# A change to a kernel

A Trainium2 kernel in raw Bass. Each change is traced through the code before it is run; then its result is given, and at the end why.

## The inputs

The reference program's inputs, by name, type and shape:

~~~text
x: float32 [3125, 128]
src: int32 [100000]
dst: int32 [100000]
edge_type_8: int32 [100000]
edge_weight1: float32 [100000, 1]
L0_gnn_W1l: float32 [128, 128]
L0_gnn_b1: float32 [128]
L0_gnn_W1r: float32 [128, 128]
L0_gnn_W2l: float32 [128, 128]
L0_gnn_b2: float32 [128]
L0_gnn_W2r: float32 [128, 128]
L1_gnn_q_w0: float32 [128, 128]
L1_gnn_q_b0: float32 [128]
L1_gnn_k_w0: float32 [128, 128]
L1_gnn_k_b0: float32 [128]
L1_gnn_v_w0: float32 [128, 128]
L1_gnn_v_b0: float32 [128]
L1_gnn_s_w0: float32 [128, 128]
L1_gnn_s_b0: float32 [128]
L1_gnn_q_w1: float32 [128, 128]
L1_gnn_q_b1: float32 [128]
L1_gnn_k_w1: float32 [128, 128]
L1_gnn_k_b1: float32 [128]
L1_gnn_v_w1: float32 [128, 128]
L1_gnn_v_b1: float32 [128]
L1_gnn_s_w1: float32 [128, 128]
L1_gnn_s_b1: float32 [128]
L2_gnn_Wq: float32 [128, 128]
L2_gnn_bq: float32 [128]
L2_gnn_Wk: float32 [128, 128]
L2_gnn_bk: float32 [128]
L2_gnn_Wv: float32 [128, 128]
L2_gnn_bv: float32 [128]
L2_gnn_Wo: float32 [128, 128]
L2_gnn_bo: float32 [128]
L2_gnn_edge_bias: float32 [8, 8]
L2_gnn_W1: float32 [128, 128]
L2_gnn_b1: float32 [128]
L2_gnn_W2: float32 [128, 128]
L2_gnn_b2: float32 [128]
L2_gnn_g1: float32 [128]
L2_gnn_be1: float32 [128]
L2_gnn_g2: float32 [128]
L2_gnn_be2: float32 [128]
L3_gnn_W1: float32 [128, 128]
L3_gnn_b1: float32 [128]
L3_gnn_W2: float32 [128, 128]
L3_gnn_b2: float32 [128]
~~~

## The kernel

This version passes the check below. Parts that the changes do not touch are left out, as marked.

~~~python
from contextlib import ExitStack
import concourse.bass as bass
from concourse import mybir
F32 = mybir.dt.float32
BF16 = mybir.dt.bfloat16
F8 = mybir.dt.float8e4
I32 = mybir.dt.int32
U8 = mybir.dt.uint8
ALU = mybir.AluOpType
ACT = mybir.ActivationFunctionType
AX = mybir.AxisListType
P = 128
N = 3125
E = 100000
D = 128
HEADS = 8
CH = D // HEADS
TYPES = 8
NB = 25
# ... lines 20 to 24 left out
GROUPS = 56
RING = 3
# ... lines 27 to 29 left out
SEVERAL = 28
# ... lines 31 to 33 left out
PICK_FROM = 2
KEPT = 3
PICKED = (GROUPS - PICK_FROM) * KEPT
MADE = {0: [0, 1], 1: [2]}
# ... lines 38 to 43 left out
STEPS = GROUP * GROUPS
# ... lines 45 to 76 left out
def in_stages(phase, after=0):
# ... lines 78 to 82 left out
def out_last(phase, after=0):
# ... lines 84 to 88 left out
def ordered(phase, order, after=0):
# ... lines 90 to 93 left out
def job_plan():
    plan, at, done, by_vector, taken = {}, 0, [], [], {False: 0, True: 0}
    for phase, stages in PHASES.items():
        for stage, b in in_stages(phase):
            for name in stages[stage]:
# ... lines 99 to 101 left out
                plan[name, b] = (at, n)
# ... lines 103 to 106 left out
                at += n
    return plan, done, by_vector
def gnn_kernel(nc, A):
    JOB, TAKEN, BY_VECTOR = job_plan()
    MARK = {}
    NORM = {}
    def job_end(name, b):
        first, n = JOB[name, b]
        return TAKEN[first + n - 1]
    ctx = ExitStack()
    with ctx:
        def sb(name, shape, dt=F32):
            return ctx.enter_context(nc.sbuf_tensor(name, shape, dt))
        def sem(name):
            return ctx.enter_context(nc.semaphore(name))
# ... lines 122 to 133 left out
        kept_hots = dram("kept_hots", [(GROUPS - PICK_FROM) * KEPT, P, NB * P], F8)
# ... lines 135 to 143 left out
        work = sb("work", [P, 8192])
        XR = sb("XR", [P, NB, D])
        H = sb("H", [P, NB, D])
        KEEP = sb("KEEP", [P, NB * D])
        src_i = sb("src_i", [P, STEPS], I32)
        dst_i = sb("dst_i", [P, STEPS], I32)
        flags = sb("flags", [P, GROUPS, GROUP + 1])
        bias = sb("bias", [P, STEPS, HEADS])
        W = sb("W", [P, 20, D])
        brow3 = sb("brow3", [3, LINEAR, D], BF16)
        affine = sb("affine", [P, 4, D])
        ebias = sb("ebias", [P, TYPES, HEADS])
        ident = sb("ident", [P, P])
        upper = sb("upper", [HI, HI])
        ones_bf = sb("ones_bf", [3, P], BF16)
        lo_iota = sb("lo_iota", [P, LO])
        lo_iota_i = sb("lo_iota_i", [P, LO], I32)
        part_i = sb("part_i", [P, 1], I32)
        head_i = sb("head_i", [P, 1], I32)
        zero_bf = sb("zero_bf", [P, PAIR * LO], BF16)
        bias_row = sb("bias_row", [P, 4 * D])
        near_idx = sb("near_idx", [P, RING, 2, GROUP], I32)
        DECAY_AT = RING * GROUP * D
        decay_plain = arena[:, DECAY_AT:DECAY_AT + (GROUP + 1) * D]
        SOURCE_AT = DECAY_AT + (GROUP + 1) * D
        source_rows = arena[:, SOURCE_AT:SOURCE_AT + 4 * P].rearrange("p (b u e) -> p b u e", b=2, u=2)
        pick_tile = outs[:, (2 * GROUP + 1) * D:(2 * GROUP + 1) * D + 2 * P].bitcast(BF16).rearrange(
            "p (b u e) -> p b u e", b=2, u=2)
        TABLE_AT = WINDOW_AT + 2 * QROWS * D - 3 * NB * D // 2
        parts3 = arena[:, TABLE_AT:TABLE_AT + 3 * NB * D // 2].bitcast(BF16).rearrange(
# ... lines 174 to 180 stand in the diff
        next_on = sb("next_on", [P, GROUPS], U8)
        chunk_on = sb("chunk_on", [P, 2, SPANS], U8)
        chunk_i = sb("chunk_i", [P, SPANS], I32)
        chunk_bit = sb("chunk_bit", [P, 2, SPANS], I32)
        unsorted_i = sb("unsorted_i", [P, 1], I32)
        slow_i = sb("slow_i", [P, 1], I32)
        sort_half = sb("sort_half", [P, P])
        sort_below = sb("sort_below", [P, SEVERAL])
        row4 = sb("row4", [P, 4], I32)
        rank_one = sb("rank_one", [P, 1], I32)
        before = sb("before", [P, 1], I32)
        small = sb("small", [P, 16])
        whole = sb("whole", [P, P])
        fenceT = sb("fenceT", [P, P])
        carT = sb("carT", [P, 3, P])
        carE = sb("carE", [P, 2, P])
        tails = sb("tails", [P, 3, D])
        contT = sb("contT", [P, P])
        contF = sb("contF", [P, P])
        head = sb("head", [P, AW])
        head_w = sb("head_w", [P, 3, HEADS])
        deg_sb = sb("deg_sb", [HI, LO])
        end_sb = sb("end_sb", [HI, LO])
        hist_tmp = sb("hist_tmp", [HI, LO])
        hist_pairs = sb("hist_pairs", [PAIR * HI, PAIR * LO])
        info = sb("info", [P, 5, NB])
        last_i = sb("last_i", [P, NB], I32)
        bn_st = sb("bn_st", [P, NB, 6])
        mean_var = sb("mean_var", [P, NB, 2])
        var = sb("var", [P, NB])
# ... lines 211 to 226 left out
        aT = work[:, 0:NODES]
        T2 = work[:, NB * D:2 * NB * D].rearrange("p (i f) -> p i f", f=D)
# ... lines 229 to 231 left out
            return last_rows[:, 0:NB * w].rearrange("p (i f) -> p i f", f=w)
        dstf, bound, rank, column_no, later, equal = (work[:, i * STEPS:(i + 1) * STEPS] for i in range(6))
        rank_i = bound.bitcast(I32)
        column_no_i = later.bitcast(I32)
        part_less_i = rank[:, 0:P].bitcast(I32)
        below = arena[:, 0:SEVERAL * STEPS // 4].bitcast(U8).rearrange("p (a t) -> p a t", a=SEVERAL)
        other_i = arena[:, 7 * STEPS:8 * STEPS].bitcast(I32)
        other = arena[:, 8 * STEPS:9 * STEPS]
        edges_back = arena[:, 0:4 * STEPS].bitcast(I32).rearrange("p (t c) -> p t c", c=4)
        MORE_AT = NB * P + STEPS + GROUP * TYPES * (1 + HEADS)
        bias_flat = bias[:, :, :].rearrange("p t h -> p (t h)")
        brow = bias_flat[0:1, NB * P:NB * P + 17 * D].rearrange("p (i f) -> p i f", f=D)
        ROWS_AT = NB * P + 17 * D
        hot_lo = bias_flat[:, ROWS_AT:ROWS_AT + GROUP * LO].bitcast(BF16).rearrange("p (b j n) -> p b j n", b=2, j=GROUP)
        LOW_AT = NB * P + STEPS
        brow_low = work[0:1, LOW_AT:LOW_AT + LINEAR * D].bitcast(BF16).rearrange("p (a i f) -> p a i f", a=2, f=D)
        brow_rest = work[0:1, LOW_AT + LINEAR * D:LOW_AT + 2 * LINEAR * D].rearrange("p (i f) -> p i f", f=D)
        GD, GS = GROUP * D, (GROUP + 1) * D
        far_q = {k: (KEEP[:, 0:GD] if k == 4 else H[:, 0:GROUP, :].rearrange("p j f -> p (j f)"))
                 .rearrange("p (j f) -> p j f", j=GROUP) for k in range(PASSES) if KINDS[k] == ATT}
        dB = [work[:, b * GS:(b + 1) * GS] for b in range(2)]
        OS = [work[:, (2 + b) * GS:(3 + b) * GS] for b in range(2)]
        lohi = work[:, 0:2 * STEPS].rearrange("p (a t) -> p a t", a=2)
        lohi_i = work[:, 2 * STEPS:4 * STEPS].bitcast(I32).rearrange("p (a t) -> p a t", a=2)
        typef = work[:, NB * P:NB * P + STEPS]
        type_i = work[:, 6 * STEPS:7 * STEPS].bitcast(I32)
        hot_ty = work[:, NB * P + STEPS:NB * P + STEPS + GROUP * TYPES].rearrange("p (j k) -> p j k", k=TYPES)
        bias_k = work[:, NB * P + STEPS + GROUP * TYPES:MORE_AT].rearrange(
            "p (j h k) -> p j h k", k=TYPES, h=HEADS)
        REST_AT = 2 * NB * D
# ... lines 262 to 274 stand in the diff
        def by_edge(a):
            return a.rearrange("p (f t) -> p t f", t=GROUP + 1)[:, 1:GROUP + 1, :]
        def column(a, t):
            return a.rearrange("p (f t) -> p f t", t=GROUP + 1)[:, :, t]
        banks_ps = ctx.enter_context(nc.psum_tensor("banks_ps", [P, 4 * 512], F32))
        bank = [banks_ps[:, b * 512:(b + 1) * 512] for b in range(4)]
        pair_ps = ctx.enter_context(nc.psum_tensor("pair_ps", [P, 4 * 512], F32))
        hist_ps, flag_ps = pair_ps[:, 0:512], pair_ps[:, 512:1024]
        iota_ps = flag_ps[:, 384:384 + LO]
        ebias_ps = flag_ps[:, 448:448 + HEADS * TYPES].rearrange("p (h k) -> p h k", k=TYPES)
        cin_ps, cout_ps = pair_ps[:, 1024:1536], pair_ps[:, 1536:2048]
        msg = banks_ps[:, 0:GS]
        prod = pair_ps[:, 0:GD].rearrange("p (j f) -> p j f", j=GROUP)
        next_q = pair_ps[:, GD:GS]
        pick_bank = [ps[:, 0:3 * D].rearrange("p (a f) -> p a f", a=3) for ps in (cin_ps, cout_ps, hist_ps)]
        LA = banks_ps[:, GS:GS + HEADS * (GROUP + 1)].rearrange("p (h t) -> p h t", h=HEADS)
        s_x = [sem(f"x_loaded{b}") for b in range(NBLK)]
        s_spare = sem("spare_rows_filled")
        s_edges = sem("edges_loaded")
        s_weights = sem("weights_loaded")
        s_parts = sem("bias_parts_laid")
        s_const = sem("constants_made")
        s_zero = sem("constants_cleared")
        s_before = sem("before_loaded")
        s_flagT = sem("flags_transposed")
        s_vec = sem("vec_done")
        s_pe = sem("pe_jobs")
        s_act = sem("act_jobs")
        s_evict = sem("projections_taken")
        s_brows = sem("bias_rows_stored")
# ... lines 305 to 311 left out
        s_begun = sem("first_window_seen")
        s_moved = sem("windows_moved_on")
        s_chunks = sem("query_chunks_stored")
        s_query = sem("edge_queries_landed")
        s_laid = sem("queries_laid")
        s_order = sem("order_checked")
        s_spilled = sem("unsorted_stored")
        s_other = sem("other_edges_loaded")
        s_rank = sem("rank_steps")
        s_row = sem("ranked_rows_laid")
        s_placed = sem("ranked_rows_stored")
        s_back = sem("sorted_edges_loaded")
        s_far = sem("far_windows_summed")
        s_on = sem("carried_on")
        s_store = [sem(f"rows_stored{o}") for o in range(OUT)]
        s_agg = sem("agg_groups")
        s_spread = sem("rows_spread")
        s_att = sem("att_steps")
        s_weigh = sem("weights_exped")
        s_rows = sem("att_rows_laid")
        s_hot = sem("hots_made")
        s_hist = sem("hist_groups")
        s_bias = sem("bias_steps")
        s_off = sem("offsets_summed")
        s_info = sem("node_info_stored")
        s_infold = sem("node_info_loaded")
        s_kvq = [sem(f"kvq_stored{i}") for i in range(QBUF)]
        s_turned = sem("pick_columns_turned")
        s_turned_sb = sem("pick_columns_laid")
        s_sources = sem("pick_sources_stored")
# ... lines 342 to 349 stand in the diff
        s_cin = sem("carry_turned")
        s_cexp = sem("carry_exps")
        s_cout = sem("carry_turned_back")
        s_head = sem("heads_landed")
        s_hexp = sem("head_exps")
        s_patch = sem("heads_stored")
        s_node = [sem(f"node_rows_landed{b}") for b in range(NBLK)]
        s_out = sem("output_stored")
        def uses(s, g=GROUPS):
# ... lines 359 to 366 stand in the diff
            return GROUP - 1 - u
        def pick_number(k, g, u):
            return (GROUPS - PICK_FROM) * sum(PICKS[j] for j in PICKS if j < k) + (g - PICK_FROM) * PICKS[k] + u
        def made_group(k, g):
            return (GROUPS - PICK_FROM) * sum(bool(made(j)) for j in range(k)) + g - PICK_FROM
        def made_number(k, g, i):
            return (GROUPS - PICK_FROM) * sum(len(made(j)) for j in range(k)) + (g - PICK_FROM) * len(made(k)) + i
        def source_loads(k, g):
            return 16 * ((GROUPS - PICK_FROM) // 2 * sum(bool(made(j)) for j in range(k)) + (g - PICK_FROM) // 2 + 1)
        def loads(k, g):
            return 16 * ((GROUPS - PICK_FROM) // 2 * sum(bool(kept(j)) for j in range(k)) + (g - PICK_FROM) // 2 + 1)
        land_count = {}
        so_far = [0] * RING
        for pass_k in range(PASSES):
            for group in range(GROUPS):
                so_far[group % RING] += 16 * (GROUP - picks(pass_k, group))
                land_count[pass_k, group] = so_far[group % RING]
        def landed(k, g):
            return land_count[k, g]
        def window_landed(k, span):
            return 16 * (att_number(k) * (SPANS // 2) + span // 2 + 1)
        def window_moved(k, g):
            return att_number(k) * (MOVES * SPANS) + g // SHARE * MOVES + 2 + g % SHARE
        def stored(k, g):
            return 16 * (k * (GROUPS // OUT + g % OUT) + g // OUT)
        def scanned(k, g):
            return sum(KINDS[j] != ATT for j in range(k)) * GROUPS + g + 1
        def per_att(k, each):
            return sum(each(j) for j in range(k) if KINDS[j] == ATT) * GROUPS
        A_STEPS = {k: 6 + (k == 4) for k in range(PASSES)}
        B_STEPS = 3
# ... lines 398 to 401 left out
        def after_a(k, g, i):
            first = A_STEPS[k] * g + B_STEPS * (g - 1)
            if isinstance(g, int) and g == 0:
                first = 0
            return first + att_base[k] + i
# ... lines 407 to 418 left out
        FIRST_BIAS = {2: "L1_gnn_k_b0", 3: "L1_gnn_k_b1", 4: "L2_gnn_bk"}
        AFFINE = ["L2_gnn_g1", "L2_gnn_be1", "L2_gnn_g2", "L2_gnn_be2"]
        wi = {n: i for i, n in enumerate(W_ORDER)}
        bi = {n: i for i, n in enumerate(B_ORDER)}
# ... lines 423 to 441 left out
        def _(v):
# ... lines 443 to 486 left out
            RANK_FIRST, RANK_EACH = 5, 2 + 3 * (STEPS // SEVERAL)
            def rank_edges():
# ... lines 489 to 496 left out
                with v.Fori(0, P) as j:
                    at = j * RANK_EACH + RANK_FIRST
                    v.wait_ge(s_other, j * 16 + 16)
                    counted(v.tensor_copy(other, other_i), at + 1)
                    counted(v.tensor_scalar(bound, dstf, sort_half[:, bass.ds(j, 1)], None, ALU.add), at + 2)
                    v.nop(nofuse=True)
                    wide = [P, SEVERAL, STEPS]
                    with v.Fori(0, STEPS // SEVERAL) as a:
                        mine = bass.ds(a * SEVERAL, SEVERAL)
                        n = at + a * 3 + 2
# ... lines 507 to 510 left out
                first = RANK_FIRST + P * RANK_EACH
                with v.Fori(0, STEPS) as t:
                    n = t * 3 + first
                    one = bass.ds(t, 1)
                    counted(v.tensor_scalar(later, column_no, column_no[:, one], None, ALU.is_gt), n + 1)
                    counted(v.scalar_tensor_tensor(equal, dstf, dstf[:, one], later, ALU.is_equal, ALU.mult), n + 2)
                    counted(v.tensor_tensor(rank, rank, equal, ALU.add), n + 3)
                first += 3 * STEPS
                counted(v.tensor_copy(rank_i, rank), first + 1)
# ... lines 520 to 532 left out
                counted(v.tensor_copy(type_i[:, :], edges_back[:, :, 2]), first + 2)
# ... lines 534 to 560 left out
            step(v.tensor_copy(dstf, dst_i[:, :]), "ordered")
            step(v.tensor_copy(tile_base[:, :], first_i[:, :]))
            step(v.tensor_copy(columns.rearrange("p (g u) -> p g u", u=KEPT),
                               src_i[:, :].rearrange("p (g j) -> p g j", j=GROUP)[:, PICK_FROM:GROUPS, GROUP - KEPT:GROUP]),
# ... lines 565 to 568 left out
            step(v.tensor_tensor(equal[:, 1:STEPS], dstf[:, 1:STEPS], dstf[:, 0:STEPS - 1], ALU.is_equal))
# ... lines 570 to 572 left out
            step(v.tensor_tensor(small[:, 1:2], dstf[:, 0:1], small[:, 0:1], ALU.is_equal))
            step(v.tensor_tensor(small[:, 2:3], dstf[:, 0:1], dstf[:, STEPS - 1:STEPS], ALU.is_equal))
# ... lines 575 to 577 left out
            step(v.tensor_tensor(typef, dstf, dstf[:, 0:1].to_broadcast([P, STEPS]), ALU.is_equal))
# ... lines 579 to 586 left out
            ahead = work[:, 5 * STEPS:6 * STEPS].rearrange("p (g j) -> p g j", j=SPAN)
# ... lines 588 to 595 left out
            step(v.tensor_scalar(next_on[:, 1:GROUPS], moved, 0.0, None, ALU.is_gt))
            firsts = dst_i[:, :].rearrange("p (a t) -> p a t", a=SPANS)[:, :, 0]
            step(v.tensor_single_scalar(chunk_i[:, :], firsts, CHUNK.bit_length() - 1, ALU.arith_shift_right))
            for i in range(2):
                step(v.tensor_single_scalar(chunk_bit[:, i, :], firsts, 2 >> i, ALU.bitwise_and))
            step(v.tensor_scalar(chunk_on[:, :, :], chunk_bit[:, :, :], 0.0, None, ALU.is_gt))
            step(v.tensor_scalar(small[:, 5:6], small[:, 5:6], 1.0, None, ALU.is_gt), "far")
            step(v.tensor_copy(lohi[:, :, :], lohi_i[:, :, :]))
            step(v.tensor_copy(lo_iota[:, :], lo_iota_i[:, :]))
            v.wait_ge(s_far, 1)
            step(v.tensor_copy(iota_ps, lo_iota[:, :]))
            def plain_group(k, g):
                ops = (ALU.mult, ALU.add) if KINDS[k] == SUM else (ALU.add, ALU.max)
                v.wait_ge(s_spread, scanned(k, g))
                v.tensor_tensor_scan(sums_plain, decay_plain, msg, 0.0, *ops).then_inc(s_agg, 1)
                if PICK_FROM <= g + 1 < GROUPS:
                    whole_rows(k, g + 1)
                if k == 0:
                    hots(g, 0)
                    hots(g, 1)
                if k == 1:
                    for part in range(3):
                        edge_bias(g, part)
                if made(k) and g + 3 < GROUPS:
                    one_hots(k, g + 3)
            def whole_rows(k, g):
                for u in range(PICKS[k]):
                    v.wait_ge(s_pick, pick_number(k, g, u) + 1)
                    v.tensor_reduce(ring_plain[:, g % RING, step_of(u), :], pick_bank[u].rearrange("p a f -> p f a"),
                                    AX.X, ALU.add).then_inc(s_whole, 1)
# ... lines 626 to 638 stand in the diff
                rest = bias_flat[:, 0:NB * D].rearrange("p (i f) -> p i f", f=D)
                step(v.tensor_copy(parts3[:, 0, :, :], H[:, :, :]))
                step(v.tensor_tensor(rest, H[:, :, :], parts3[:, 0, :, :], ALU.subtract))
                step(v.tensor_copy(parts3[:, 1, :, :], rest))
                step(v.tensor_tensor(rest, rest, parts3[:, 1, :, :], ALU.subtract))
                step(v.tensor_copy(parts3[:, 2, :, :], rest), f"parts{k}")
            def take_block_apart(k, b):
                b0, b1 = BLOCKS[b]
                if k == 5:
                    v.wait_ge(s_norm, 3 * NBLK + b + 1)
                else:
                    v.wait_ge(s_act, job_end("lin0" if k == 1 else "lin5", b))
                rows3 = H[:, b0:b1, :]
                rest = work[:, REST_AT:REST_AT + (b1 - b0) * D].rearrange("p (i f) -> p i f", f=D)
                step(v.tensor_copy(parts3[:, 0, b0:b1, :], rows3))
                step(v.tensor_tensor(rest, rows3, parts3[:, 0, b0:b1, :], ALU.subtract))
                step(v.tensor_copy(parts3[:, 1, b0:b1, :], rest))
                step(v.tensor_tensor(rest, rest, parts3[:, 1, b0:b1, :], ALU.subtract))
                step(v.tensor_copy(parts3[:, 2, b0:b1, :], rest), f"parts{k}")
            def begin_hots(k):
                if made(k):
                    v.wait_ge(s_table, table_count(k))
                    v.wait_ge(s_act, job_end(f"T_h{k}", NBLK - 1))
                    step(v.tensor_copy(tile_no, lo_iota[:, 1:NB + 1].unsqueeze(2).to_broadcast([P, NB, P])))
                    one_hots(k, PICK_FROM)
            def hots(g, part):
                b = g % 2
                first = g * GROUP
                if part == 0:
                    ready(s_hist, g)
                hot, width = ((hot_lo, LO), (hot_hi, HI))[part]
                v.tensor_tensor(hot[:, b, :, :],
                                lohi[:, part, first:first + GROUP].unsqueeze(2).to_broadcast([P, GROUP, width]),
                                iota_ps[:, 0:width].unsqueeze(1).to_broadcast([P, GROUP, width]),
                                ALU.is_equal).then_inc(s_hot, 1)
            def edge_bias(g, part):
                first = g * GROUP
                g3 = g * 3
                ready(s_bias, g3 + part)
                if part == 0:
                    v.tensor_tensor(hot_ty[:, :, :],
                                    typef[:, first:first + GROUP].unsqueeze(2).to_broadcast([P, GROUP, TYPES]),
                                    iota_ps[:, 0:TYPES].unsqueeze(1).to_broadcast([P, GROUP, TYPES]),
                                    ALU.is_equal).then_inc(s_bias, 1)
# ... lines 683 to 687 left out
                else:
                    v.tensor_reduce(bias[:, first:first + GROUP, :], bias_k, AX.X, ALU.add).then_inc(s_bias, 1)
            def part_a(k, g):
                s, b, first = g % RING, g % 2, g * GROUP
# ... lines 692 to 699 left out
                chain(v.copy_predicated(prod, late[:, first:first + GROUP].unsqueeze(2).to_broadcast(wide),
# ... lines 701 to 707 left out
                if k == 4:
                    chain(v.tensor_tensor(scores, scores, bias[:, first:first + GROUP, :], ALU.add))
# ... lines 710 to 717 left out
            def move_on(k, g):
                rows3, span = window[:, g // SHARE % 2, :, :], g // SHARE
                at = window_moved(k, g)
# ... lines 721 to 725 left out
                if g % SHARE == 0:
                    moved(2, SHARE + 2, chunk_on[:, 0, span:span + 1], at - 1)
                    moved(1, SHARE + 1, chunk_on[:, 1, span:span + 1], at)
                else:
                    moved(1, SHARE + 1 - g % SHARE, next_on[:, g:g + 1], at)
# ... lines 731 to 804 left out
            def finish_setup():
                v.wait_ge(s_far, 1)
                step(v.tensor_scalar(slow_i[:, :], flag_ps[:, 300:301], 0.0, None, ALU.is_gt))
                step(v.tensor_scalar(small[:, 6:7], flag_ps[:, 300:301], 0.0, None, ALU.is_equal))
                step(v.tensor_scalar(late[:, :], work[:, 5 * STEPS:6 * STEPS], 0.0, small[:, 6:7], ALU.is_gt, ALU.mult),
# ... lines 810 to 812 left out
                step(v.tensor_copy(whole[:, :], flag_ps[:, 0:P]))
                step(v.tensor_copy(contT[:, :], flag_ps[:, P:2 * P]))
                step(v.tensor_scalar(contF[:, :], contT[:, :], -1.0, -NEG, ALU.add, ALU.mult))
                step(v.tensor_scalar(fenceT[:, :], whole[:, :], -1.0, -NEG, ALU.add, ALU.mult))
                step(v.memset(LD[:, :, :, :], 0.0))
                step(v.memset(ones_bf[:, :], 1.0))
            def prepare_weights():
                v.wait_ge(s_weights, 16 * N_WEIGHTS)
                step(v.tensor_copy(ebias_ps, ebias[:, :, :].rearrange("p k h -> p h k")))
                for name in ("L1_gnn_q_w0", "L1_gnn_q_w1", "L2_gnn_Wq"):
                    step(v.tensor_scalar(W[:, wi[name], :], W[:, wi[name], :], SCALE, None, ALU.mult))
                for name in ("L1_gnn_q_b0", "L1_gnn_q_b1", "L2_gnn_bq"):
                    step(v.tensor_scalar(brow[:, bi[name], :], brow[:, bi[name], :], SCALE, None, ALU.mult))
                parts = brow3[0:1, :, :], brow_low[:, 0, :, :], brow_low[:, 1, :, :]
                rest = brow[:, 0:LINEAR, :]
                for i, part in enumerate(parts):
                    step(v.tensor_copy(part, rest), "biases")
                    if i < 2:
                        step(v.tensor_tensor(brow_rest, rest, part, ALU.subtract))
                        rest = brow_rest
            def run_pass(k):
                if KINDS[k] != ATT:
                    if k == 0:
                        take_apart(k)
                    begin_hots(k)
                    for g in range(GROUPS):
                        if k == 0 and g == GROUPS // 2:
                            finish_setup()
                        if k == 0 and g == GROUPS * 3 // 4:
                            prepare_weights()
# ... lines 843 to 849 stand in the diff
                    part_a(k, 0)
                    for g in range(GROUPS):
                        if g + 1 < GROUPS:
                            part_a(k, g + 1)
                        part_b(k, g)
                    b = (GROUPS - 1) % 2
                    step(v.tensor_copy(tails[:, 0, :], column(OS[b], GROUP)))
                    for i, a in ((1, MS), (2, LS)):
                        step(v.tensor_copy(tails[:, i, :].rearrange("p (h c) -> p h c", c=CH),
                                           a[:, (GROUPS - 1) % RING, :, GROUP].unsqueeze(2).to_broadcast([P, HEADS, CH])),
                             f"tails{k}")
            def fence_flags():
                step(v.tensor_scalar(flags[:, :, :], flags[:, :, :], -1.0, -NEG, ALU.add, ALU.mult), "fences")
            def degrees():
                v.wait_ge(s_hist, GROUPS + 2)
                step(v.tensor_copy(hist_pairs[:, :], hist_ps[0:PAIR * HI, 0:PAIR * LO]), "pairs")
                step(v.memset(MLS[:, :, :, :, :], 0.0))
                v.wait_ge(s_hist, GROUPS + 3)
                step(v.tensor_copy(deg_sb[:, :], hist_ps[0:HI, 256:256 + LO]))
                step(v.memset(hist_tmp[:, :], 1.0))
                step(v.tensor_tensor_scan(end_sb[:, :], hist_tmp[:, :], deg_sb[:, :], 0.0, ALU.mult, ALU.add),
                     "row_totals")
                v.wait_ge(s_off, 1)
                step(v.tensor_copy(small[0:HI, 4:5], flag_ps[0:HI, 256:257]))
                step(v.tensor_scalar(end_sb[:, :], end_sb[:, :], small[0:HI, 4:5], None, ALU.add), "info")
            deg, end, has, per_degree, tmp_n = (info[0:NP, i, :] for i in range(5))
            def node_tables():
                v.wait_ge(s_infold, 32)
                step(v.tensor_scalar(end, end, -1.0, 0.0, ALU.add, ALU.max))
                step(v.tensor_copy(last_i[0:NP, :], end), "last")
# ... lines 880 to 920 left out
            def clear_carries(k, name):
                v.wait_ge(s_evict, job_end(name, NBLK - 1))
                step(v.memset(banks_ps[:, :], 0.0))
                step(v.memset(work[:, 0:4 * GS], 0.0), f"cleared{k}")
# ... lines 925 to 1040 left out
        def _(act):
# ... lines 1042 to 1071 left out
            def stage_far(k, s, first):
                act.copy(near_idx[:, s, 0, :], src_i[:, bass.ds(first, GROUP)]).then_inc(s_idx, 1)
                act.activation(near_idx[:, s, 1, :], dst_i[:, bass.ds(first, GROUP)], ACT.Copy)\
# ... lines 1075 to 1081 left out
            def carry_on(s, to):
                act.activation(LA[:, :, 1:GROUP + 1], DE[:, to, 1, :, :], ACT.Exp).then_inc(s_weigh, 1)
                act.copy(LA[:, :, 0], LS[:, s, :, GROUP])
                act.copy(column(msg, 0), column(OS[1 - to], GROUP)).then_inc(s_on, 1)
            def lay_rows(k, s, b, g, store_done):
# ... lines 1087 to 1090 left out
                act.copy(out_att[:, b, :, D:AW].rearrange("p j (a h) -> p j a h", a=2),
                         MLS[:, s, :, :, 1:GROUP + 1].rearrange("p a h j -> p j a h")).then_inc(s_rows, 1)
                for j0, j1 in HALVES if isinstance(g, int) and g == GROUPS - 1 else [(0, GROUP)]:
                    act.copy(out_att[:, b, j0:j1, 0:D], by_edge(OS[b])[:, j0:j1, :]).then_inc(s_rows, 1)
            def lay_fences(b, g):
                act.copy(fences[:, b, :, :],
                         flags[:, bass.ds(g, 1), :].to_broadcast([P, HEADS, GROUP + 1]))
            def last_max(s, b, g):
                ins = act.copy(UA[:, b, 1, :, 0], MS[:, (s - 1) % RING, :, GROUP])
                if isinstance(g, int) and g == 0:
                    ins.then_inc(s_begun, 1)
            def lay_queries(k, s, b, g):
# ... lines 1103 to 1109 left out
                act.copy(next_q, rows3[:, 1, :])
                act.copy(prod, rows3[:, 0, :].unsqueeze(1).to_broadcast([P, GROUP, D])).then_inc(s_laid, 1)
            def lay_far(k, s, b, g):
# ... lines 1113 to 1115 left out
                act.copy(prod, far_q[k]).then_inc(s_laid, 1)
# ... lines 1117 to 1151 left out
                    lay_rows(k, g % RING, g % 2, g, stored(k, g))
                    if g + RING < GROUPS:
                        stage_far(k, g % RING, (g + RING) * GROUP)
            def run_pass(k):
                if KINDS[k] == ATT:
                    with act.If(slow > 0):
                        far_pass(k)
                    with act.Else():
                        near_pass(k)
                    return
                act.wait_ge(s_act, job_end({0: "T_h0", 1: "T_h1", 5: "up4", 6: "lin5"}[k], NBLK - 1))
                if k == 5:
                    act.wait_ge(s_evict, job_end("down4", NBLK - 1))
                if k == 0:
                    act.wait_ge(s_turned, 1)
                    act.copy(columns_turned, cin_ps[0:PICKED // 2, 0:2 * P].rearrange("p (a e) -> p a e", a=2))\
                        .then_inc(s_turned_sb, 1)
                if made(k):
                    number_tiles(k, PICK_FROM)
                for g in range(GROUPS + 1):
                    if g:
                        lay_sums(k, g - 1)
                    if g < GROUPS:
                        act.copy(decay_plain.rearrange("p (f t) -> p f t", t=GROUP + 1),
                                 flags[:, g, :].unsqueeze(1).to_broadcast([P, D, GROUP + 1]))
                        act.wait_ge(s_land[g % RING], landed(k, g))
                        if picks(k, g):
                            act.wait_ge(s_whole, pick_number(k, g, PICKS[k] - 1) + 1)
                        act.copy(by_edge(msg), ring_plain[:, g % RING, :, :])
                        act.copy(column(msg, 0), column(sums_plain, GROUP) if g else zero_bf[:, 0:D])\
# ... lines 1182 to 1189 stand in the diff
                    act.wait_ge(s_store[(g - 1) % OUT], stored(k, g - 1) + 16)
                elif k:
                    for o in range(OUT):
                        act.wait_ge(s_store[o], stored(k, o))
                for j0, j1 in HALVES if g == GROUPS - 1 else [(0, GROUP)]:
                    act.copy(out_plain[:, j0:j1, :], by_edge(sums_plain)[:, j0:j1, :]).then_inc(s_rows, 1)
            def number_tiles(k, g):
                n = len(made(k))
# ... lines 1198 to 1215 stand in the diff
                act.wait_ge(s_vec, MARK[f"head_in{k}"])
                act.activation(head_w[:, 1:3, :], head_w[:, 1:3, :], ACT.Exp).then_inc(s_hexp, 1)
            for stage, b in in_stages("start"):
                if stage == 0:
                    take_root("h0", b)
                elif stage == 1:
                    scale_rows("h0", b)
                else:
                    turned("T_h0", b, KEEP)
            act.wait_ge(s_vec, MARK["flags"])
            run_pass(0)
            for _, b in in_stages("right0"):
                laid("xw0", b, KN)
            for stage, b in in_stages("sage1"):
                if stage == 0:
                    turned("T_agg0", b, aT)
                elif stage == 1:
                    rectified_sum("lin0", b, H)
                else:
                    turned("T_h1", b, KEEP)
            run_pass(1)
            for _, b in in_stages("right1"):
                laid("xw1", b, KN)
            for stage, b in in_stages("sage2"):
                if stage == 0:
                    turned("T_agg1", b, aT)
                elif stage == 1:
                    rectified_sum("lin1", b, node_rows(1))
                elif stage == 2:
                    take_root("in2", b)
# ... lines 1246 to 1295 left out
        def _(pe):
# ... lines 1297 to 1344 left out
            def pick(k, g, it=None):
                for u in range(PICKS[k]):
# ... lines 1347 to 1350 left out
                    else:
                        await_count(s_onehot, made_number(k, g, made(k).index(u)) + 1, 2 * len(made(k)), it)
                        hot = hot_made[k, u, g % 2]
                    if g > PICK_FROM:
# ... lines 1355 to 1367 left out
            def pick_rows(k):
                pe.wait_ge(s_vec, MARK[f"parts{k}"])
                first = PICK_FROM
                for g in range(first, first + 2):
# ... lines 1372 to 1374 left out
                with pe.Fori(0, (GROUPS - first) // 2 - 1) as it:
                    for g in range(first + 2, first + 4):
# ... lines 1377 to 1492 left out
        def _(sp):
# ... lines 1494 to 1498 left out
            for b, (b0, b1) in enumerate(BLOCKS):
# ... lines 1500 to 1504 left out
                for p0, p1 in ((0, EVEN), (EVEN, FULL)):
                    sp.dma_start(dst[p0:p1, :], by_row[p0:p1, :]).then_inc(s_edges, 16)
                sp.dma_start(dst[FULL:FULL + 1, 0:REST], A[name][FULL * STEPS:E].rearrange("(p t) -> p t", p=1))\
                    .then_inc(s_edges, 16)
            row_ends = A["dst"][0:FULL * STEPS].rearrange("(p t) -> p t", t=STEPS)[:, STEPS - 1:STEPS]
            for p0, p1 in ((0, EVEN), (EVEN, FULL)):
                sp.dma_start(before[1 + p0:1 + p1, :], row_ends[p0:p1, :],
                             allow_slow_non_contiguous=True).then_inc(s_before, 16)
            for b, (b0, b1) in enumerate(BLOCKS):
                sp.wait_ge(s_norm, NORM["h0", b])
                sp.dma_start(block_of(table[0], b), H[0:NP, b0:b1, :]).then_inc(s_table, 16)
            for i, n in enumerate(W_ORDER):
                sp.dma_start(W[:, i, :], A[n]).then_inc(s_weights, 16)
            for i, n in enumerate(B_ORDER):
                sp.dma_start(brow[:, i, :], A[n].unsqueeze(0)).then_inc(s_weights, 16)
            for i, n in enumerate(AFFINE):
                sp.dma_start(affine[:, i, :], A[n].partition_broadcast(P)).then_inc(s_weights, 16)
            sp.dma_start(ebias[:, :, :].rearrange("p k h -> p (k h)"),
                         A["L2_gnn_edge_bias"].rearrange("k h -> (k h)").partition_broadcast(P))\
                .then_inc(s_weights, 16)
            sp.dma_start(colb[:, :], A["L2_gnn_b1"].unsqueeze(1), allow_slow_non_contiguous=True)\
                .then_inc(s_weights, 16)
            def store_rows(k):
                w = AW if KINDS[k] == ATT else D
                dst = rows[KINDS[k]].rearrange("(p t) f -> p (t f)", t=STEPS)
                if k == 0:
                    sp.wait_ge(s_turned_sb, 1)
                    sp.dma_start(sources.rearrange("(a r) e -> r a e", a=2), columns_turned).then_inc(s_sources, 16)
                    sp.wait_ge(s_sources, 16)
                if made(k):
# ... lines 1535 to 1542 stand in the diff
                for g in range(GROUPS):
                    for half, (j0, j1) in enumerate(HALVES if g == GROUPS - 1 else [(0, GROUP)]):
                        if KINDS[k] == ATT:
                            sp.wait_ge(s_rows, rows_base[k] + 2 * (g + 1) + half)
                        else:
                            sp.wait_ge(s_rows, rows_base[k] + g + 1 + half)
                        sp.dma_start(dst[:, (g * GROUP + j0) * w:(g * GROUP + j1) * w],
                                     slot_out(k, g)[:, j0:j1, :].rearrange("p j f -> p (j f)"))\
# ... lines 1551 to 1556 stand in the diff
            def load_sources(k, g):
                n, first = len(made(k)), (g - PICK_FROM) * KEPT + KEPT - 1 - made(k)[-1]
                if g - 2 >= PICK_FROM:
# ... lines 1560 to 1565 stand in the diff
                             kept_hots[first:first + len(kept(k))].rearrange("u p n -> p u n"))\
                    .then_inc(s_back8[g % 2], 16)
            def spread_biases(k):
                first, n = bi[FIRST_BIAS[k]], 3 + (k != 4)
                sp.dma_start(bias_row[:, 0:n * D], bias_rows[first * D:(first + n) * D].partition_broadcast(P))\
                    .then_inc(s_brow, 16)
            def store_kvq(k, name):
                for b, (b0, b1) in enumerate(BLOCKS):
                    rows3 = kvq[:, b % QBUF, 0:b1 - b0, :]
                    queries = rows3[:, :, 2 * D:3 * D]
                    done = s_kvq[b % QBUF]
                    sp.wait_ge(s_evict, job_end(name, b))
                    sp.dma_start(block_of(table[k], b), rows3[:, :, 0:2 * D]).then_inc(done, 16)
                    sp.dma_start(block_of(qtable[k], b), queries).then_inc(done, 16)
                for b in range(NBLK - QBUF, NBLK):
                    sp.wait_ge(s_kvq[b % QBUF], kvq_count(k, b))
                pairs = bass.AP(qtable[k].tensor, 0, [[CHUNK * D, CHUNKS], [1, QROWS * D]])
                sp.dma_start(qchunks[k], pairs).then_inc(s_chunks, 16)
            def store_linear(k, name):
                for b, (b0, b1) in enumerate(BLOCKS):
                    sp.wait_ge(s_act, job_end(name, b))
                    sp.dma_start(block_of(table[k], b), H[0:NP, b0:b1, :]).then_inc(s_table, 16)
            store_rows(0)
            sp.wait_ge(s_vec, MARK["biases"])
            for i in range(2):
                sp.dma_start(brow3[1 + i:2 + i, :, :], brow_low[:, i, :, :]).then_inc(s_parts, 16)
            sp.dma_start(bias_rows.rearrange("(o n) -> o n", o=1),
                         brow[:, :, :].rearrange("p i f -> p (i f)")).then_inc(s_brows, 16)
            sp.wait_ge(s_vec, MARK["info"])
            for i, a in enumerate((deg_sb, end_sb)):
# ... lines 1596 to 1612 left out
            for b, (b0, b1) in enumerate(BLOCKS):
# ... lines 1614 to 1618 left out
            for b, (b0, b1) in enumerate(BLOCKS):
# ... lines 1620 to 1624 left out
        def _(pool):
# ... lines 1626 to 1653 left out
            def run_pass(k):
# ... lines 1655 to 1675 left out
                with pool.Else():
                    for g in range(GROUPS):
                        s, first = g % RING, g * GROUP
# ... lines 1679 to 1682 left out
                        for j in range(GROUP):
                            fetch(ring[:, s, j, :], table[k], src_i[:, first + j:first + j + 1], s_land[s])
# ... lines 1685 to 1687 left out
            def fetch_nodes(k):
# ... lines 1689 to 1700 left out
                for b, (b0, b1) in enumerate(BLOCKS):
                    for i in range(b0, b1):
                        fetch(node_rows(k)[:, i, :], rows[KINDS[k]], last_i[0:NP, i:i + 1], s_node[b])
            def place_edges():
                first, each = 5, 2 + 3 * (STEPS // SEVERAL)
# ... lines 1706 to 1708 left out
                with pool.Fori(1, P) as j:
                    pool.wait_ge(s_rank, j * each + first)
# ... lines 1711 to 1752 left out
~~~

## The check

Each version is built for the chip and then run in the instruction-level simulator with its race detector on. The run must end, and the outputs must be finite and agree with the reference within bounds. A version can fail by a data race, a semaphore race, a deadlock, NaN or inf, wrong values, a read of memory that it has not written, or a refusal by the build. The simulator fills memory that was never written with NaN and refuses most reads of bytes that still belong to an earlier tile.

## Change 1, to the kernel above

~~~diff
--- before.py
+++ after.py
@@ -174,7 +174,6 @@
             "p (a i f) -> p a i f", a=3, f=D)
         h_flat = H[:, :, :].rearrange("p i f -> p (i f)")
         tile_no = h_flat[:, 0:NB * P // 2].bitcast(BF16).rearrange("p (i e) -> p i e", e=P)
-        hot_small = h_flat[:, NB * P // 2:NB * P].bitcast(F8).rearrange("p (u n) -> p u n", u=2)
         tile_base = sb("tile_base", [P, 1])
         first_i = sb("first_i", [P, 1], I32)
         late = sb("late", [P, STEPS], U8)
@@ -262,13 +261,16 @@
         columns = work[:, LOW_AT + 17 * D + NB * P // 2:LOW_AT + 17 * D + NB * P // 2 + PICKED]
         columns_at = LOW_AT + 17 * D + NB * P // 2 + PICKED
         columns_turned = work[0:PICKED // 2, columns_at:columns_at + 2 * P].rearrange("p (a e) -> p a e", a=2)
-        HOT = NB * P // 2
-        made_at = {(0, 0, 0): (bias_flat, 0), (0, 1, 0): (bias_flat, HOT),
-                   (0, 0, 1): (work, 2 * STEPS), (0, 1, 1): (work, LOW_AT + 17 * D),
-                   (1, 2, 0): (work, MORE_AT), (1, 2, 1): (work, MORE_AT + HOT)}
-        hot_made = {key: a[:, at:at + HOT].bitcast(BF16).rearrange("p (i e) -> p i e", e=P)
-                    for key, (a, at) in made_at.items()}
+        def made(k):
+            return MADE.get(k, [])
         KEPT_AT = NB * P // 4
+        made_at = {(0, 0): (bias_flat, 0), (0, 1): (work, 2 * STEPS),
+                   (1, 0): (work, MORE_AT), (1, 1): (work, MORE_AT + KEPT_AT)}
+        def made_flat(k, b):
+            (a, at), n = made_at[k, b], len(made(k))
+            return a[:, at:at + n * KEPT_AT].bitcast(F8).rearrange("p (u n) -> p u n", u=n)
+        hot_made = {(k, u, b): made_flat(k, b)[:, i, :].rearrange("p (i e) -> p i e", e=P)
+                    for k, b in made_at for i, u in enumerate(made(k))}
         def kept_flat(k, b):
             n = len(kept(k))
             return work[:, b * n * KEPT_AT:(b + 1) * n * KEPT_AT].bitcast(F8).rearrange("p (u n) -> p u n", u=n)
@@ -342,8 +344,7 @@
         s_source = [sem(f"pick_sources_loaded{b}") for b in range(2)]
         s_tile = sem("pick_tiles_numbered")
         s_onehot = sem("pick_onehots_made")
-        s_small = sem("pick_onehots_narrowed")
-        s_kept = sem("pick_onehots_stored")
+        s_kept = [sem(f"pick_onehots_stored_{b}") for b in range(2)]
         s_back8 = [sem(f"pick_onehots_loaded{b}") for b in range(2)]
         s_pick = sem("rows_picked")
         s_whole = sem("picked_rows_whole")
@@ -359,8 +360,6 @@
             return len(range(s, g, RING))
         def picks(k, g):
             return PICKS[k] if k in PICKS and g >= PICK_FROM else 0
-        def made(k):
-            return MADE.get(k, [])
         def kept(k):
             return {1: [0, 1], 5: [0, 1, 2], 6: [0, 1, 2]}.get(k, [])
         def step_of(u):
@@ -626,13 +625,13 @@
             def one_hots(k, g):
                 v.wait_ge(s_tile, made_group(k, g) + 1)
                 if g - 2 >= PICK_FROM:
-                    v.wait_ge(s_small, made_number(k, g - 2, len(made(k)) - 1) + 1)
+                    v.wait_ge(s_kept[g % 2], source_loads(k, g - 2))
                 for i, u in enumerate(made(k)):
                     for piece in range(PIECES):
                         t0, t1 = piece * PIECE, (piece + 1) * PIECE
                         ins = v.tensor_tensor(hot_made[k, u, g % 2][:, t0:t1, :],
                                               pick_tile[:, g % 2, len(made(k)) - 1 - i, :].unsqueeze(1).to_broadcast([P, PIECE, P]),
-                                              tile_no[:, t0:t1, :], ALU.is_equal)
+                                              tile_no[:, t0:t1, :], ALU.is_equal, saturate=False)
                     ins.then_inc(s_onehot, 1)
             def take_apart(k):
                 v.wait_ge(s_norm, NBLK)
@@ -843,7 +842,8 @@
                         plain_group(k, g)
                     v.wait_ge(s_agg, scanned(k, GROUPS - 1))
                     if made(k):
-                        v.wait_ge(s_kept, 16 * (made_group(k, GROUPS - 1) + 1))
+                        for g in (GROUPS - 2, GROUPS - 1):
+                            v.wait_ge(s_kept[g % 2], source_loads(k, g))
                 else:
                     v.wait_ge(s_begun, att_number(k) + 1)
                     move_on(k, 0)
@@ -1182,8 +1182,6 @@
                             .then_inc(s_spread, 1)
                         if made(k) and g + 3 < GROUPS:
                             number_tiles(k, g + 3)
-                        if made(k) and PICK_FROM <= g + 2 < GROUPS:
-                            narrow(k, g + 2)
             def lay_sums(k, g):
                 act.wait_ge(s_agg, scanned(k, g))
                 if g:
@@ -1198,18 +1196,6 @@
                 act.wait_ge(s_source[g % 2], source_loads(k, g))
                 act.activation(pick_tile[:, g % 2, 0:n, :], source_rows[:, g % 2, 0:n, :], ACT.Relu,
                                bias=tile_base[:, 0:1]).then_inc(s_tile, 1)
-            def narrow(k, g):
-                for i, u in enumerate(made(k)):
-                    act.wait_ge(s_onehot, made_number(k, g, i) + 1)
-                    if i == 0 and made_group(k, g):
-                        act.wait_ge(s_kept, 16 * made_group(k, g))
-                    act.copy(hot_small[:, i, :], hot_made[k, u, g % 2].rearrange("p i e -> p (i e)"), saturate=False)\
-                        .then_inc(s_small, 1)
-                n, first = len(made(k)), (g - PICK_FROM) * KEPT + made(k)[0]
-                act.wait_ge(s_small, made_number(k, g, n - 1) + 1)
-                act.dma_start(kept_hots[first:first + n].rearrange("u p n -> p u n").bitcast(BF16),
-                              hot_small[:, 0:n, :].bitcast(BF16))\
-                    .then_inc(s_kept, 16)
             def carry_exps(k):
                 act.wait_ge(s_vec, MARK[f"carry_in{k}"])
                 act.activation(carE[:, :, :], carE[:, :, :], ACT.Exp).then_inc(s_cexp, 1)
@@ -1535,8 +1521,10 @@
                     load_sources(k, PICK_FROM)
                     load_sources(k, PICK_FROM + 1)
                     load_sources(k, PICK_FROM + 2)
+                    keep(k, PICK_FROM)
                 if kept(k):
-                    sp.wait_ge(s_kept, 16 * made_group(1 if k == 1 else 2, PICK_FROM))
+                    for g in (GROUPS - 2, GROUPS - 1):
+                        sp.wait_ge(s_kept[g % 2], source_loads(0 if k == 1 else 1, g))
                     sp.wait_ge(s_vec, MARK[f"parts{k}"])
                     load_kept(k, PICK_FROM)
                     load_kept(k, PICK_FROM + 1)
@@ -1551,6 +1539,8 @@
                             .then_inc(s_store[g % OUT], 16)
                     if made(k) and g + 5 < GROUPS:
                         load_sources(k, g + 5)
+                    if made(k) and g + 3 < GROUPS:
+                        keep(k, g + 3)
                     if kept(k) and PICK_FROM + 2 <= g + 3 < GROUPS:
                         sp.wait_ge(s_pick, pick_number(k, g + 1, len(kept(k)) - 1) + 1)
                         load_kept(k, g + 3)
@@ -1560,6 +1550,11 @@
                     sp.wait_ge(s_tile, made_group(k, g - 2) + 1)
                 sp.dma_start(source_rows[:, g % 2, 0:n, :],
                              sources[first:first + n, :].partition_broadcast(P)).then_inc(s_source[g % 2], 16)
+            def keep(k, g):
+                n, first = len(made(k)), (g - PICK_FROM) * KEPT + made(k)[0]
+                sp.wait_ge(s_onehot, made_number(k, g, n - 1) + 1)
+                sp.dma_start(kept_hots[first:first + n].rearrange("u p n -> p u n"), made_flat(k, g % 2))\
+                    .then_inc(s_kept[g % 2], 16)
             def load_kept(k, g):
                 first = (g - PICK_FROM) * KEPT
                 sp.dma_start(kept_flat(k, g % 2),
~~~

### Trace

1. Hunks in order.
- `hot_small` (in H) is removed.
- `made_at` is rekeyed to (k, b). `made_flat` is an F8 view, `hot_made` is sliced from it, and `made` moves up.
- `s_small` goes, and `s_kept` becomes two semaphores by group parity. The old `made` is deleted.
- `one_hots` waits on `s_kept[g % 2]` and writes F8 with `saturate=False`.
- Vector's end-of-pass wait covers both parities.
- ScalarE loses the `narrow` call and its body, DMA included.
- SP gains `keep(k, PICK_FROM)`, new waits before `load_kept`, `keep(k, g + 3)` in the loop, and the body of `keep`.

2. Names and space. `hot_made` is built at once and needs `made`, which is now defined above it. `kept` is called only inside `kept_flat`, at call time. STEPS is 784 (SPANS and CHUNK aside, GROUP is 14 for 56 groups over 100000/128 edges). KEPT_AT = 800 words = 3200 F8 bytes = 25*128, so each view rearranges to [P, 25, 128]. The regions:
- (0,0) is bias_flat 0..1600.
- (0,1) is work 1568..3168.
- (1,0) is work 4992..5792, since MORE_AT = 3200+784+1008.
- (1,1) is work 5792..6592.

Each lies inside a range that the old one-hots of the same pass held. `lohi` ends at 1568, `typef` starts at 3200, and `bias_k` ends at 4992. No neighbour is crossed.

3. Are the operands legal? Inputs are bf16 in SBUF and the output is F8 in SBUF; 0 and 1 are exact in F8. One-byte elements may start anywhere by the Trainium skill's SBUF page, and the PSUM width rule does not apply. `pick` now gives TensorE F8 for made one-hots. The kept ones already came from an F8 `kept_flat` against the same bf16 `parts3`. Whether `tensor_tensor` takes `saturate` is not printed; `act.copy` took it for the same conversion. This stays a small doubt.

4. Semaphore counts. `source_loads(0, 2)` = 16, g=3 gives 16 on the other parity, g=4 gives 32, and g=54 and g=55 give 432. For k=1, g=2 gives 16*(27+1) = 448. `keep` runs once for g=2 and then for g+3 = 3..55, which is 54 groups, 27 per parity. The counts agree. For k=5 and 6 the wait is 16*(27+27) = 864, which matches two made passes.

5. Can two DMAs be in flight on one `s_kept`? `keep(0, 4)` waits for the one-hots of 4. `one_hots(0, 4)` first waits `s_kept[0]` >= 16, so `keep(0, 2)` is complete. The middle case, 30 after 28, is the same. Across passes, `keep(1, 2)` needs the one-hot of pass 1, and Vector makes it only after waiting 432 on both parities. SP's wait for 432, placed after `keep(1, 2)`, is already met through that chain, so the new DMA's partial increments cannot decide it.

6. Overwrite of a one-hot slot. `one_hots(k, g+3)` replaces the slot of g+1. The DMA reader is closed by the `s_kept` wait. TensorE as reader: `whole_rows(k, g+1)` runs earlier in the same `plain_group` and waits `s_pick` for every pick of g+1. At g=1, group 4 replaces group 2 after `whole_rows(2)`; at g=52, 55 replaces 53 after `whole_rows(53)`.

7. Waits lost with `narrow`. It made ScalarE wait for `s_onehot` of g+2 in iteration g. Did that protect `pick_tile`? `number_tiles(k, g+3)` overwrites the slot read by `one_hots(g+1)`, which sits in `plain_group(g-2)`. ScalarE in iteration g first runs `lay_sums(k, g-1)`, with `act.wait_ge(s_agg, scanned(k, g))` for g-1. That scan comes after `one_hots(g+1)` on Vector's FIFO queue. For g=1, tile 4 replaces tile 2, read in `begin_hots` before scan 0. For g=52, tile 55 replaces tile 53, read in group 50 before scan 51. The order survives.

8. Deadlock at the start. `keep(0, 2)` waits for `s_onehot`. That needs `s_tile`, then `s_source`, whose loads SP issued just before, then the table, stored before `store_rows(0)`. For k=1 the loads also precede it, and the tables come from `store_linear`. No link leads back to a later SP instruction.

9. Deadlock in the loop. At SP's g, `keep(g+3)` needs `one_hots(g+3)` at the end of `plain_group(g)`. Its inputs: source rows g+3 issued at SP's g-2, `keep(g+1)` at g-2, and `load_kept(g+1)` at g-2 for the picks. The tile is numbered by ScalarE in iteration g, before the `lay_sums(g)` SP has already seen. At g=28 and g=42 `finish_setup` and `prepare_weights`, in their printed lines, wait only on `s_far` and on weights issued earlier. No cycle.

10. DRAM slots. In pass 0 `first` = (g-2)*3 with n = 2; in pass 1 it is (g-2)*3+2 with n = 1. Pass 1 reloads slots 0 and 1 while writing slot 2, which are disjoint. Reloads follow the full parity counts.

11. Reuse after a pass. Pass 0's (0,0) is overwritten by `edge_bias` in pass 1, after Vector's end wait. (0,1) is overwritten by `load_kept(1, ...)`, after SP's wait, and by `aT`. `T_agg0` depends on node fetches that use `last_i`, made by `node_tables`, which needs the histogram work after Vector's pass 0 if placed as its marks suggest. In pass 1, could another engine write work 4992..6592 while `keep(1, 54)` or `keep(1, 55)` still reads? `aT` ends at word 3200. `node_rows(1)` sits in `last_rows`, whose address and whose fetch waits are left out. Previously ScalarE read the one-hots there before the last row stores; now only Vector waits for the DMA. Nothing printed places `last_rows` in that range.

12. Forecast. Counts, slot reuse and queue order all close. The riskiest new access is SP's DMA read of the one-hot buffers against Vector's rewrite, closed by `v.wait_ge(s_kept[g % 2], source_loads(k, g - 2))`. Residual doubts are the unseen placement of `last_rows` and the `saturate` keyword. A pass is expected.

Verdict before the run: it passes the check (chance of passing: 76 in 100).

### Result

The version passed the check. It also gave the right result on a Trainium2 chip.

## Why change 1 passed

A near version failed with a semaphore race:

~~~text
SemaphoreRace: SP (I-18829) increments semaphore 167:pick_onehots_stored from 16 to 32 and is not ordered after DVE (I-491)'s wait for it >= 16, which can be met by SP (I-18823) (incremented it to 16) and also by this update: on hardware the wait may pass after either.
~~~

From that version to this one:

~~~diff
--- before.py
+++ after.py
@@ -345,5 +345,5 @@
         s_tile = sem("pick_tiles_numbered")
         s_onehot = sem("pick_onehots_made")
-        s_kept = sem("pick_onehots_stored")
+        s_kept = [sem(f"pick_onehots_stored_{b}") for b in range(2)]
         s_back8 = [sem(f"pick_onehots_loaded{b}") for b in range(2)]
         s_pick = sem("rows_picked")
@@ -626,5 +626,5 @@
                 v.wait_ge(s_tile, made_group(k, g) + 1)
                 if g - 2 >= PICK_FROM:
-                    v.wait_ge(s_kept, 16 * (made_group(k, g - 2) + 1))
+                    v.wait_ge(s_kept[g % 2], source_loads(k, g - 2))
                 for i, u in enumerate(made(k)):
                     for piece in range(PIECES):
@@ -843,5 +843,6 @@
                     v.wait_ge(s_agg, scanned(k, GROUPS - 1))
                     if made(k):
-                        v.wait_ge(s_kept, 16 * (made_group(k, GROUPS - 1) + 1))
+                        for g in (GROUPS - 2, GROUPS - 1):
+                            v.wait_ge(s_kept[g % 2], source_loads(k, g))
                 else:
                     v.wait_ge(s_begun, att_number(k) + 1)
@@ -1523,5 +1524,6 @@
                     keep(k, PICK_FROM)
                 if kept(k):
-                    sp.wait_ge(s_kept, 16 * made_group(1 if k == 1 else 2, PICK_FROM))
+                    for g in (GROUPS - 2, GROUPS - 1):
+                        sp.wait_ge(s_kept[g % 2], source_loads(0 if k == 1 else 1, g))
                     sp.wait_ge(s_vec, MARK[f"parts{k}"])
                     load_kept(k, PICK_FROM)
@@ -1553,5 +1555,5 @@
                 sp.wait_ge(s_onehot, made_number(k, g, n - 1) + 1)
                 sp.dma_start(kept_hots[first:first + n].rearrange("u p n -> p u n"), made_flat(k, g % 2))\
-                    .then_inc(s_kept, 16)
+                    .then_inc(s_kept[g % 2], 16)
             def load_kept(k, g):
                 first = (g - PICK_FROM) * KEPT
~~~

The riskiest point is that SP may have two one-hot stores in flight. `one_hots(k, 3)` has no store to wait for, since 3 - 2 is below `PICK_FROM`, so `keep(k, 3)` can start while `keep(k, 2)` is still running.

With one `s_kept`, Vector's wait for 16 before group 4 could be met with help from the second store. The message says this: I-18823 raises it to 16, and I-18829 goes from 16 to 32 unordered after the wait of I-491. The pairs are likely `keep(0, 2)`, `keep(0, 3)` and the wait in `one_hots(0, 4)`.

The DMA page gives the rule: engines finish independently, so two DMAs in flight need a semaphore each when a wait counts only the first. With `s_kept[g % 2]`, the next increment of the same semaphore comes from `keep(k, g)`. It waits for `s_onehot`, which Vector gives only after `v.wait_ge(s_kept[g % 2], source_loads(k, g - 2))`, so each parity has one store in flight.

The old kernel used one semaphore safely: `narrow` ran `act.wait_ge(s_kept, 16 * made_group(k, g))` before each later store. Across passes, Vector waits for 432 on both parities before making pass 1's one-hots.

The trace in hindsight. Step 5 decided it, with step 4's counts, which recount: 27 stores per parity and pass, so 432, 448 and 864.

- Step 2, "`kept` is called only inside `kept_flat`": `loads`, `store_rows` and `load_kept` call it too, all later.
- Step 11, "now only Vector waits for the DMA": SP also waits for pass 1's stores, 864 per parity, before pass 5's `load_kept`.

Left-out lines or inference carry GROUP = 14 (step 2), the `parts3` operand in `pick` (step 3), and `aT` ending at 3200 and where `last_rows` lies (step 11).

The result settles that `saturate` is accepted and that the simulator found no clash with `last_rows`.

To carry over. When a change lets a second DMA start before the first is known to be complete, check whether both increment one semaphore. With one semaphore per buffer slot, check that each slot's next DMA is ordered after the wait for its previous one, or after the increments which that wait counts.
